# A change to a kernel

A Trainium2 kernel in raw Bass. Each change is traced through the code before it is run; then its result is given, and at the end why.

## The inputs

The reference program's inputs, by name, type and shape:

~~~text
L0_attn_x: float32 [32, 256, 128]
L0_attn_Wq: float32 [128, 128]
L0_attn_bq: float32 [128]
L0_attn_Wk: float32 [128, 128]
L0_attn_bk: float32 [128]
L0_attn_Wv: float32 [128, 128]
L0_attn_bv: float32 [128]
L0_attn_Wo: float32 [128, 128]
L0_attn_bo: float32 [128]
L0_attn_Er: float32 [256, 8]
L0_ffn_weights: float32 [128, 128]
L0_ffn_scale: float32 [128]
L0_ffn_bias: float32 [128]
L1_attn_w_qkv: float32 [128, 3072]
L1_attn_w_out: float32 [1024, 128]
L1_attn_b_out: float32 [128]
L1_attn_w_th: float32 [16, 16]
L1_ffn_gate_w: float32 [8, 128]
L1_ffn_expert_w: float32 [8, 128, 128]
L2_attn_W_qkv: float32 [384, 128]
L2_ffn_Wr: float32 [128, 16]
L2_ffn_Wg: float32 [16, 128, 64]
L2_ffn_Wu: float32 [16, 128, 64]
L2_ffn_Wd: float32 [16, 64, 128]
L2_ffn_Sg: float32 [128, 128]
L2_ffn_Su: float32 [128, 128]
L2_ffn_Sd: float32 [128, 128]
L3_attn_w_qkv: float32 [128, 384]
L3_attn_b_qkv: float32 [384]
L3_attn_w_out: float32 [128, 128]
L3_attn_b_out: float32 [128]
L3_ffn_w_gate: int32 [384, 128]
L3_ffn_w_up: int32 [384, 128]
L3_ffn_w_down: int32 [128, 384]
~~~

## The kernel

This version passes the check below. Parts that the changes do not touch are left out, as marked.

~~~python
from contextlib import ExitStack
import numpy as np
import concourse.bass as bass
from concourse import mybir
F32 = mybir.dt.float32
BF16 = mybir.dt.bfloat16
I32 = mybir.dt.int32
ALU = mybir.AluOpType
ACT = mybir.ActivationFunctionType
AX = mybir.AxisListType
P = 128
S = 256
# ... lines 13 to 62 left out
    at, cols, parts = {}, 0, []
# ... lines 64 to 67 left out
        at[name] = (cols, a.shape[1])
# ... lines 69 to 72 left out
class Signal:
    def __init__(self, nc, name, per=1):
        self.sem, self.per = nc.alloc_semaphore(name=name), per
    def at(self, t, k):
        return t * self.per + k
# ... lines 78 to 87 left out
def network(nc, ins, out):
# ... lines 89 to 92 left out
    with ctx:
# ... lines 94 to 130 left out
        with nc.cleanup_on_exit():
            stored = Signal(nc, "stored")
# ... lines 133 to 140 left out
def setup(nc, ins, g):
    wt, const, bias_row, ones_row, col, c = (g[k] for k in ("wt", "const", "bias_row", "ones_row", "col", "c"))
    bank, wqx, er_win, mix, wd2, x_all = (g[k] for k in ("bank", "wqx", "er_win", "mix", "wd2", "x_all"))
    with ExitStack() as ctx:
# ... lines 145 to 156 left out
        loaded, x_in, prepared, turned, moved, chain = (Signal(nc, n) for n in (
            "loaded", "x_in", "prepared", "turned", "moved", "chain"))
        small_ps, er_ready, shifted = (Signal(nc, n) for n in ("small_ps", "er_ready", "shifted"))
# ... lines 160 to 258 left out
                        h = par * 8 + hp
                        did(dve.tensor_copy(wqx[:, hp, 64 * par:64 * par + 64].rearrange("p (i d) -> p i d", d=DK),
                                            wt[:, WQ0:WQ0 + 1, DK * h:DK * h + DK].broadcast_to([P, 8, DK])))
                settle()
                dve.memset(half_ident[0:1, 0:1], 0.5).then_inc(moved.sem, 1)
                dve.wait_ge(small_ps.sem, 2)
                dve.tensor_copy(er_rev[:, :], bank[6][:, :]).then_inc(er_ready.sem, 1)
            @block.tensor
            def _(pe):
                pe.wait_ge(prepared.sem, 1)
                for b in range(7):
                    lo, hi = 4 * b, min(4 * b + 4, NWT)
                    for k in range(lo, hi):
                        rows = 8 if k == GW1 else P
                        last = pe.transpose(bank[b][:, (k - lo) * P:(k - lo) * P + rows], raw[0:rows, k, :],
                                            c("ident")[0:rows, 0:rows])
                    last.then_inc(turned.sem, 1)
                pe.matmul(bank[7][:, 0:HEADS], c("spread_heads")[0:HEADS, :], thT[:, :], start=True, stop=True).then_inc(small_ps.sem, 1)
                pe.wait_ge(moved.sem, 1)
                for t in range(2):
                    last = pe.matmul(bank[6][:, :], er_rep[:, t, :, :].rearrange("p h d -> p (h d)"), back[:, t, :],
                                     start=(t == 0), stop=(t == 1))
                last.then_inc(small_ps.sem, 1)
def x_tiles(g, t, n):
    return g["x_all"][:, bass.ds(t * (n * P), n * P)].rearrange("p (k d) -> p k d", d=P)
def norm_parts(nc, sb, pre, n):
    return {
        "n": n, "stats": sb(pre + "stats", [P, n, 6]), "mv": sb(pre + "mv", [P, n, 2]), "apart": sb(pre + "apart", [P, n]), "mean": sb(pre + "mean", [P, n]), "var": sb(pre + "var", [P, n]),
        "power": sb(pre + "power", [P, n]), "rstd": sb(pre + "rstd", [P, n]), "xn": sb(pre + "xn", [P, n, P]),
        "var_ready": Signal(nc, pre + "var_ready"), "rstd_ready": Signal(nc, pre + "rstd_ready"),
        "xn_ready": Signal(nc, pre + "xn_ready", n), "steps": Signal(nc, pre + "norm_steps", n + 5), "power_set": Signal(nc, pre + "power_set"),
    }
def norm_stats(dve, g, ln, t):
    n, x = ln["n"], x_tiles(g, t, ln["n"])
    ch = Chain(dve, ln["steps"], t)
    for k in range(n):
        ch.did(dve.bn_stats(ln["stats"][:, k, :], x[:, k, :]))
    ch.settle()
    ch.did(dve.tensor_tensor(ln["mv"][:, :, 0:2], ln["stats"][:, :, 1:3], ln["stats"][:, :, 4:6], ALU.add))
    ch.did(dve.tensor_tensor(ln["apart"][:, :], ln["stats"][:, :, 1], ln["stats"][:, :, 4], ALU.subtract))
    ch.settle()
    ch.did(dve.tensor_scalar(ln["mean"][:, :], ln["mv"][:, :, 0], 0.5, None, ALU.mult))
    ch.did(dve.tensor_tensor(ln["apart"][:, :], ln["apart"][:, :], ln["apart"][:, :], ALU.mult))
    ch.settle()
    ch.did(dve.scalar_tensor_tensor(out=ln["var"][:, :], in0=ln["apart"][:, :], scalar=P / 4, in1=ln["mv"][:, :, 1], op0=ALU.mult, op1=ALU.add))
    ch.settle()
    ch.end()
    dve.tensor_scalar(ln["var"][:, :], ln["var"][:, :], 1.0 / P, EPS, ALU.mult, ALU.add).then_inc(ln["var_ready"].sem, 1)
def norm_apply(dve, g, ln, t):
    n, x = ln["n"], x_tiles(g, t, ln["n"])
    dve.wait_ge(ln["rstd_ready"].sem, ln["rstd_ready"].at(t, 1))
    for k in range(n):
        dve.tensor_scalar(ln["xn"][:, k, :], x[:, k, :], ln["mean"][:, k:k + 1], ln["rstd"][:, k:k + 1],
                          ALU.subtract, ALU.mult).then_inc(ln["xn_ready"].sem, 1)
def norm_vector(dve, g, ln, t):
    norm_stats(dve, g, ln, t)
    norm_apply(dve, g, ln, t)
def norm_pool(pool, ln, t):
    pool.wait_ge(ln["var_ready"].sem, ln["var_ready"].at(t, 1))
    pool.tensor_tensor(ln["rstd"][:, :], ln["var"][:, :], ln["power"][:, :], ALU.pow).then_inc(ln["rstd_ready"].sem, 1)
def norm_pool_setup(pool, ln):
    pool.memset(ln["power"][:, :], -0.5).then_inc(ln["power_set"].sem, 1)
    pool.wait_ge(ln["power_set"].sem, 1)
def turn_tokens(pe, g, ln, ps, signal, t):
    for k in range(ln["n"]):
        pe.wait_ge(ln["xn_ready"].sem, ln["xn_ready"].at(t, k + 1))
        last = pe.transpose(ps[:, k * P:(k + 1) * P], ln["xn"][:, k, :], g["c"]("ident"))
    last.then_inc(signal.sem, 1)
def add_bias(pe, g, out, row, stop):
    return pe.matmul(out, g["ones_row"][:, :], g["bias_row"][:, row * P:(row + 1) * P], start=False, stop=stop)
def each_turn(eng, n, turn):
    if n > 1:
        with eng.Fori(0, n - 1) as t:
            turn(t, t + 1)
    turn(n - 1, None)
def ffn0(nc, g, NB, pre):
    N = 4
    with ExitStack() as ctx:
        sb = lambda name, shape, dt=F32: ctx.enter_context(nc.sbuf_tensor(name, shape, dt))
        ln = norm_parts(nc, sb, pre, N)
# ... lines 339 to 344 stand in the diff
            @block.vector
            def _(dve):
                def turn(t, nxt):
# ... lines 348 to 362 stand in the diff
            def _(pool):
                norm_pool_setup(pool, ln)
                with pool.Fori(0, turns) as t:
                    norm_pool(pool, ln, t)
            @block.scalar
            def _(act):
                with act.Fori(0, turns) as t:
                    act.wait_ge(xT_ps.sem, xT_ps.at(t, 1))
                    act.copy(xT[:, :], turned[:, :]).then_inc(xT_ready.sem, 1)
            @block.tensor
# ... lines 373 to 378 stand in the diff
                    last.then_inc(y_ps.sem, 1)
                    if nxt is not None:
                        turn_tokens(pe, g, ln, turned, xT_ps, nxt)
                turn_tokens(pe, g, ln, turned, xT_ps, 0)
                each_turn(pe, turns, turn)
def ffn1(nc, g, NB, pre):
    N, E = 4, 8
    SPREAD, OWN = 6, 4
    with ExitStack() as ctx:
        sb = lambda name, shape, dt=F32: ctx.enter_context(nc.sbuf_tensor(name, shape, dt))
        ln = norm_parts(nc, sb, pre, N)
        xT_new = sb(pre + "xT_new", [P, N * P])
        xT = sb(pre + "xT", [P, N * P])
        score = sb(pre + "score", [P, N, E])
        key = sb(pre + "key", [P, N, E])
        chosen = sb(pre + "chosen", [P, N, 2 * E])
        best = sb(pre + "best", [P, N])
        choice = sb(pre + "choice", [2 * E, N * P], BF16)
        rows = sb(pre + "rows", [2 * E, E * P], BF16)
        own = sb(pre + "own", [P, OWN, N * P])
        names = ("xT_ps", "xT_ready", "adopted", "gate_ps", "routed", "choice_ps", "choice_ready", "rows_ready", "cleared", "added")
        s = {n: Signal(nc, pre + n) for n in names}
        spread_ps, own_ready, own_used = (Signal(nc, pre + n, E) for n in ("spread_ps", "own_ready", "own_used"))
        routing = Signal(nc, pre + "routing", 6)
        misc, acc, spread_b = g["bank"][0], g["bank"][1], g["bank"][2:2 + SPREAD]
        turns = NB * 2 // N
        c = g["c"]
        with nc.Block() as block:
            @block.vector
            def _(dve):
                def route(t):
                    ch = Chain(dve, routing, t)
                    dve.wait_ge(s["gate_ps"].sem, s["gate_ps"].at(t, 1))
                    ch.did(dve.tensor_copy(score[:, :, :], misc[:, 0:N * E].rearrange("p (k e) -> p k e", e=E)))
                    ch.settle()
                    first_largest(dve, ch, score, best, key, chosen[:, :, 0:E], c("rank8"), N, E)
                    ch.end()
                    dve.nop().then_inc(s["routed"].sem, 1)
                def choice_in(t):
                    dve.wait_ge(s["choice_ps"].sem, s["choice_ps"].at(t, 1))
                    dve.tensor_copy(choice[:, :], misc[0:2 * E, :]).then_inc(s["choice_ready"].sem, 1)
                def turn(t, nxt):
                    dve.wait_ge(s["adopted"].sem, s["adopted"].at(t, 1))
                    for e in range(E):
                        dve.wait_ge(spread_ps.sem, spread_ps.at(t, e + 1))
                        if e >= OWN:
                            dve.wait_ge(own_used.sem, own_used.at(t, e - OWN + 1))
                        dve.tensor_tensor(own[:, e % OWN, :], spread_b[e % SPREAD][:, :], xT[:, :], ALU.mult).then_inc(own_ready.sem, 1)
                        if nxt is not None:
                            if e == 0:
                                norm_stats(dve, g, ln, nxt)
                            if e == 1:
                                norm_apply(dve, g, ln, nxt)
                            if e == 5:
                                route(nxt)
                    if nxt is not None:
                        choice_in(nxt)
                    dve.wait_ge(own_used.sem, own_used.at(t, E))
                    x = x_tiles(g, t, N)
                    dve.tensor_tensor(x, acc[:, :].rearrange("p (k d) -> p k d", d=P), x, ALU.add).then_inc(s["added"].sem, 1)
                dve.nop().then_inc(s["added"].sem, 1)
                dve.memset(chosen[:, :, :], 0.0).then_inc(s["cleared"].sem, 1)
                dve.tensor_copy(rows[:, :].rearrange("p (e d) -> p e d", d=P),
                                c("ident")[0:2 * E, 0:E].unsqueeze(2).broadcast_to([2 * E, E, P])).then_inc(s["rows_ready"].sem, 1)
                norm_vector(dve, g, ln, 0)
                dve.wait_ge(s["cleared"].sem, 1)
                route(0)
                choice_in(0)
                each_turn(dve, turns, turn)
            @block.gpsimd
            def _(pool):
                norm_pool_setup(pool, ln)
                with pool.Fori(0, turns) as t:
                    norm_pool(pool, ln, t)
            @block.scalar
            def _(act):
                def x_in(t):
                    act.wait_ge(s["xT_ps"].sem, s["xT_ps"].at(t, 1))
                    act.copy(xT_new[:, :], misc[:, :]).then_inc(s["xT_ready"].sem, 1)
                def adopt(t):
# ... lines 459 to 469 left out
            def _(pe):
# ... lines 471 to 484 left out
                def turn(t, nxt):
# ... lines 486 to 488 left out
                    for e in range(E):
# ... lines 490 to 498 left out
                        if nxt is not None:
                            if e == 2:
                                turn_tokens(pe, g, ln, misc, s["xT_ps"], nxt)
# ... lines 502 to 506 left out
                turn_tokens(pe, g, ln, misc, s["xT_ps"], 0)
# ... lines 508 to 523 left out
def ffn2(nc, g, NB, pre):
# ... lines 525 to 527 left out
    with ExitStack() as ctx:
        sb = lambda name, shape, dt=F32: ctx.enter_context(nc.sbuf_tensor(name, shape, dt))
        ln = norm_parts(nc, sb, pre, N)
# ... lines 531 to 549 left out
        names = ("xT_ps", "xT_ready", "adopted", "logit_ps", "shifted", "exped", "weight_ready", "split", "wT_ps", "wT_ready", "pick_ready", "cleared")
        s = {n: Signal(nc, pre + n) for n in names}
        pair_ps, tanhed, gated, hid_used = (Signal(nc, pre + n, NP) for n in ("pair_ps", "tanhed", "gated", "hid_used"))
        share_ready, hid_ready = Signal(nc, pre + "share_ready", NP - 1), Signal(nc, pre + "hid_ready", NP - 1)
        chain = Signal(nc, pre + "chain", NP)
        routing = Signal(nc, pre + "routing", 1 + 3 + 5 + 1 + 5 + 1)
        splitting = Signal(nc, pre + "splitting", 5)
        added = Signal(nc, pre + "added")
# ... lines 558 to 562 left out
        with nc.Block() as block:
            @block.vector
            def _(dve):
# ... lines 566 to 606 left out
                def turn(t, nxt):
# ... lines 608 to 610 left out
                    for j in range(NP):
# ... lines 612 to 618 left out
                        if nxt is not None:
                            if j == 0:
                                norm_stats(dve, g, ln, nxt)
                            if j == 1:
                                norm_apply(dve, g, ln, nxt)
# ... lines 624 to 639 left out
                dve.nop().then_inc(added.sem, 1)
# ... lines 641 to 666 left out
            def _(act):
                def x_in(t):
                    act.wait_ge(s["xT_ps"].sem, s["xT_ps"].at(t, 1))
# ... lines 670 to 698 left out
            def _(pe):
# ... lines 700 to 720 left out
                def turn(t, nxt):
                    pe.wait_ge(s["adopted"].sem, s["adopted"].at(t, 1))
                    pe.wait_ge(s["wT_ready"].sem, s["wT_ready"].at(t, 1))
                    for j in range(NP):
# ... lines 725 to 737 left out
                        if nxt is not None:
                            if j == 2:
                                turn_tokens(pe, g, ln, misc, s["xT_ps"], nxt)
# ... lines 741 to 747 left out
                turn_tokens(pe, g, ln, misc, s["xT_ps"], 0)
# ... lines 749 to 751 left out
def ffn3(nc, g, NB, pre):
    N, NH = 4, 3
    with ExitStack() as ctx:
        sb = lambda name, shape, dt=F32: ctx.enter_context(nc.sbuf_tensor(name, shape, dt))
        ln = norm_parts(nc, sb, pre, N)
# ... lines 757 to 759 left out
        xT_ps, xT_ready = Signal(nc, pre + "xT_ps"), Signal(nc, pre + "xT_ready")
        part_ps, tanhed, hid_ready, down_ps = (Signal(nc, pre + n, NH) for n in ("part_ps", "tanhed", "hid_ready", "down_ps"))
        chain = Signal(nc, pre + "chain", NH)
        added = Signal(nc, pre + "added")
# ... lines 764 to 766 left out
        with nc.Block() as block:
            @block.vector
            def _(dve):
                def turn(t, nxt):
                    ch = Chain(dve, chain, t)
                    for j in range(NH):
# ... lines 773 to 778 left out
                        if nxt is not None and j == 0:
                            norm_apply(dve, g, ln, nxt)
# ... lines 781 to 784 left out
                dve.nop().then_inc(added.sem, 1)
# ... lines 786 to 793 left out
            def _(act):
                def x_in(t):
                    act.wait_ge(xT_ps.sem, xT_ps.at(t, 1))
# ... lines 797 to 806 left out
            def _(pe):
                def turn(t, nxt):
# ... lines 809 to 812 left out
                    if nxt is not None:
                        turn_tokens(pe, g, ln, misc, xT_ps, nxt)
# ... lines 815 to 821 left out
                turn_tokens(pe, g, ln, misc, xT_ps, 0)
                each_turn(pe, turns, turn)
def att2(nc, g, NB, pre):
    N = 2
    with ExitStack() as ctx:
        sb = lambda name, shape, dt=F32: ctx.enter_context(nc.sbuf_tensor(name, shape, dt))
        ln = norm_parts(nc, sb, pre, N)
# ... lines 829 to 836 left out
        names = ("xT_ps", "xT_ready", "qk_ps", "qk_ready", "v_ps", "v_ready", "score_ps", "low_ready", "exped", "probT_ps", "probT_ready", "out_ps")
        s = {n: Signal(nc, pre + n, 2 if n == "exped" else 1) for n in names}
        chain = Signal(nc, pre + "chain", 3)
        turned, qk_b, v_b, score_b, probT_b, out_b = g["bank"][0:6]
        with nc.Block() as block:
            @block.vector
            def _(dve):
# ... lines 844 to 846 left out
                def turn(t, nxt):
# ... lines 848 to 850 left out
                    if nxt is not None:
                        norm_stats(dve, g, ln, nxt)
                        norm_apply(dve, g, ln, nxt)
# ... lines 854 to 873 left out
            def _(act):
                def x_in(t):
                    act.wait_ge(s["xT_ps"].sem, s["xT_ps"].at(t, 1))
# ... lines 877 to 894 left out
            def _(pe):
# ... lines 896 to 908 left out
                def turn(t, nxt):
# ... lines 910 to 914 left out
                    if nxt is not None:
                        turn_tokens(pe, g, ln, turned, s["xT_ps"], nxt)
# ... lines 917 to 925 left out
                turn_tokens(pe, g, ln, turned, s["xT_ps"], 0)
# ... lines 927 to 929 left out
def att0(nc, g, NB, pre):
    N, U, R = 2, S // 8, S // 16
    with ExitStack() as ctx:
        sb = lambda name, shape, dt=F32: ctx.enter_context(nc.sbuf_tensor(name, shape, dt))
        ln = norm_parts(nc, sb, pre, N)
# ... lines 935 to 946 left out
        s = {n: Signal(nc, pre + n) for n in ("xT_ps", "xT_ready", "proj_ps", "q_ready", "k_ready", "v_ready",
                                              "o_ps", "oT_ready", "out_ps", "cleared", "added")}
        qx_ps, qx_read, heads_ready = Signal(nc, pre + "qx_ps", 4), Signal(nc, pre + "qx_read", 4), Signal(nc, pre + "heads_ready", 4)
        score_ps, low_ready, inverted, normed, probT_ps, moved_act, moved_dve = (Signal(nc, pre + n, R) for n in (
            "score_ps", "low_ready", "inverted", "normed", "probT_ps", "moved_act", "moved_dve"))
        exped = Signal(nc, pre + "exped", 2 * R)
# ... lines 953 to 961 left out
        with nc.Block() as block:
            @block.vector
            def _(dve):
# ... lines 965 to 982 left out
                def turn(t, nxt):
                    for r in range(R + 2):
# ... lines 985 to 1002 left out
                        if nxt is not None:
                            if r == 1:
                                norm_stats(dve, g, ln, nxt)
                            if r == 2:
                                norm_apply(dve, g, ln, nxt)
# ... lines 1008 to 1042 left out
            def _(act):
                def x_in(t):
                    act.wait_ge(s["xT_ps"].sem, s["xT_ps"].at(t, 1))
# ... lines 1046 to 1077 left out
            def _(pe):
# ... lines 1079 to 1115 left out
                def turn(t, nxt):
                    scores(t, 1)
                    for r in range(R):
# ... lines 1119 to 1125 left out
                        if nxt is not None:
                            if r == 4:
                                turn_tokens(pe, g, ln, turned, s["xT_ps"], nxt)
# ... lines 1129 to 1147 left out
                turn_tokens(pe, g, ln, turned, s["xT_ps"], 0)
# ... lines 1149 to 1153 left out
def att3(nc, g, NB, pre):
    N = 2
    with ExitStack() as ctx:
        sb = lambda name, shape, dt=F32: ctx.enter_context(nc.sbuf_tensor(name, shape, dt))
        ln = norm_parts(nc, sb, pre, N)
# ... lines 1159 to 1173 left out
        s = {n: Signal(nc, pre + n) for n in ("xT_ps", "xT_ready", "qk_ps", "lin_ready", "exped", "part_ready", "swapped", "feat_ready", "swap_ps", "rot_ready",
                                              "v_ps", "v_ready", "oT_ready", "out_ps", "cleared")}
        pick_ready, q_ready = Signal(nc, pre + "pick_ready", 8), Signal(nc, pre + "q_ready", 2)
        den_ps, num_ps, logged, inverted, w_ready, w_used = (Signal(nc, pre + n, HEADS) for n in (
            "den_ps", "num_ps", "logged", "inverted", "w_ready", "w_used"))
        refined = Signal(nc, pre + "refined", 2 * HEADS)
        added = Signal(nc, pre + "added")
# ... lines 1181 to 1185 left out
        with nc.Block() as block:
            @block.vector
            def _(dve):
# ... lines 1189 to 1197 left out
                def turn(t, nxt):
                    for h in range(HEADS):
# ... lines 1200 to 1210 left out
                        if nxt is not None:
                            if h == 0:
                                norm_stats(dve, g, ln, nxt)
                            if h == 2:
                                norm_apply(dve, g, ln, nxt)
# ... lines 1216 to 1262 left out
            def _(act):
                def x_in(t):
                    act.wait_ge(s["xT_ps"].sem, s["xT_ps"].at(t, 1))
# ... lines 1266 to 1309 left out
            def _(pe):
# ... lines 1311 to 1342 left out
                def turn(t, nxt):
                    pe.wait_ge(s["v_ready"].sem, s["v_ready"].at(t, 1))
                    for h in range(HEADS):
# ... lines 1346 to 1350 left out
                        if nxt is not None:
                            if h == 3:
                                turn_tokens(pe, g, ln, turned, s["xT_ps"], nxt)
# ... lines 1354 to 1365 left out
                turn_tokens(pe, g, ln, turned, s["xT_ps"], 0)
# ... lines 1367 to 1370 left out
def att1(nc, g, NB, pre):
# ... lines 1372 to 1374 left out
    with ExitStack() as ctx:
        sb = lambda name, shape, dt=F32: ctx.enter_context(nc.sbuf_tensor(name, shape, dt))
        ln = norm_parts(nc, sb, pre, N)
# ... lines 1378 to 1389 left out
        s = {n: Signal(nc, pre + n) for n in ("xT_ps", "xT_ready", "first_ps", "first_ready", "out_ps", "cleared", "out_read")}
        q_ps, q_act, q_dve = (Signal(nc, pre + n, G // 2) for n in ("q_ps", "q_act", "q_dve"))
        k_ps, k_ready = Signal(nc, pre + "k_ps", G), Signal(nc, pre + "k_ready", G)
        v_ps, v_act, v_dve, score_ps, masked_ready, low_ready, moved_ready, exped, prob_ready, pv_ps, oT_ready = (
            Signal(nc, pre + n, B) for n in ("v_ps", "v_act", "v_dve", "score_ps", "masked_ready", "low_ready", "moved_ready",
                                             "exped", "prob_ready", "pv_ps", "oT_ready"))
        mix_ps, mixed_ready = Signal(nc, pre + "mix_ps", 2 * B), Signal(nc, pre + "mixed_ready", 2 * B)
        chain = Signal(nc, pre + "chain", 2 * B + 1)
# ... lines 1398 to 1406 left out
        with nc.Block() as block:
            @block.vector
            def _(dve):
# ... lines 1410 to 1415 left out
                def turn(t, nxt):
                    ch = Chain(dve, chain, t)
                    for b in range(B):
# ... lines 1419 to 1429 left out
                        if nxt is not None and b == 1:
                            norm_apply(dve, g, ln, nxt)
# ... lines 1432 to 1471 left out
            def _(act):
                def x_in(t):
                    act.wait_ge(s["xT_ps"].sem, s["xT_ps"].at(t, 1))
# ... lines 1475 to 1527 left out
            def _(pe):
# ... lines 1529 to 1588 left out
                def turn(t, nxt):
                    for b in range(B):
                        if b + 1 < B:
                            values_and_scores(t, b + 1)
                        if nxt is not None and b == 2:
                            turn_tokens(pe, g, ln, turned, s["xT_ps"], nxt)
# ... lines 1595 to 1617 left out
                turn_tokens(pe, g, ln, turned, s["xT_ps"], 0)
# ... lines 1619 to 1645 left out
~~~

## The check

Each version is built for the chip and then run in the instruction-level simulator with its race detector on. The run must end, and the outputs must be finite and agree with the reference within bounds. A version can fail by a data race, a semaphore race, a deadlock, NaN or inf, wrong values, a read of memory that it has not written, or a refusal by the build. The simulator fills memory that was never written with NaN and refuses most reads of bytes that still belong to an earlier tile.

## Change 1, to the kernel above

~~~diff
--- before.py
+++ after.py
@@ -339,6 +339,7 @@
         xT = sb(pre + "xT", [P, N * P])
         y = sb(pre + "y", [P, N, P])
         xT_ps, xT_ready, y_ps, chain = Signal(nc, pre + "xT_ps"), Signal(nc, pre + "xT_ready"), Signal(nc, pre + "y_ps"), Signal(nc, pre + "chain", 2)
+        bank_free = Signal(nc, pre + "bank_free")
         turned, prod = g["bank"][0], g["bank"][1]
         turns = NB * 2 // N
         with nc.Block() as block:
@@ -348,15 +349,17 @@
                     ch = Chain(dve, chain, t)
                     if nxt is not None:
                         norm_stats(dve, g, ln, nxt)
+                        dve.wait_ge(xT_ps.sem, xT_ps.at(t, 1))
+                        norm_apply(dve, g, ln, nxt)
                     dve.wait_ge(y_ps.sem, y_ps.at(t, 1))
                     ch.did(dve.tensor_scalar(y[:, :, :], prod[:, :].rearrange("p (k d) -> p k d", d=P), 100.0, -100.0, ALU.min, ALU.max))
-                    if nxt is not None:
-                        norm_apply(dve, g, ln, nxt)
                     ch.settle()
+                    dve.nop().then_inc(bank_free.sem, 1)
                     x = x_tiles(g, t, N)
                     ch.did(dve.scalar_tensor_tensor(out=x, in0=y[:, :, :], scalar=0.5, in1=x, op0=ALU.mult, op1=ALU.add))
                     ch.settle()
                     ch.end()
+                dve.nop().then_inc(bank_free.sem, 1)
                 norm_vector(dve, g, ln, 0)
                 each_turn(dve, turns, turn)
             @block.gpsimd
@@ -373,6 +376,7 @@
             def _(pe):
                 def turn(t, nxt):
                     pe.wait_ge(xT_ready.sem, xT_ready.at(t, 1))
+                    pe.wait_ge(bank_free.sem, bank_free.at(t, 1))
                     for k in range(N):
                         pe.matmul(prod[:, k * P:(k + 1) * P], xT[:, k * P:(k + 1) * P], g["wt"][:, WF0, :], start=True, stop=False)
                         last = add_bias(pe, g, prod[:, k * P:(k + 1) * P], B_F0, True)
~~~

### Trace

1. Hunks in order.
 - Hunk 1 allocates one semaphore, `bank_free`, per=1; no buffer is added.
 - Hunk 2 moves `norm_apply(dve, g, ln, nxt)` (buffer `xn`) ahead of the `y_ps` wait, behind a new wait on `xT_ps`. It adds a nop increment of `bank_free` after the clamp's settle and one before `norm_vector`.
 - Hunk 3 adds a PE wait on `bank_free` before the matmuls into `prod` (bank 1).

2. Values of `bank_free`. `at(t, k)` is `t * self.per + k`, so PE in turn t waits for t+1. The leading nop gives 1, and DVE turn t gives t+2. Turn 0 needs 1 and has it from the leading nop. Turn 1 needs 2, from DVE turn 0. The last turn T-1 needs T, from DVE turn T-2; the final increment to T+1 is unused. The counts fit.

3. Does the nop fire before the clamp has read `prod`? The PSUM page of the Trainium skill warns that a nop's increment waits only for dispatch, not completion. Here `ch.did(...)` on the clamp is followed by `ch.settle()` and then `dve.nop().then_inc(bank_free.sem, 1)`. The body of `Chain` is left out; its printed uses, such as the settles between dependent steps in `norm_stats`, have settle wait for the counted work, and `chain` has per=2 for exactly the two `did` calls left here. The nop therefore stands behind a wait for the clamp. The leading nop guards a bank that no earlier turn of this block has written.

4. Is `prod` still protected, now that `xn_ready` no longer follows the clamp? PE turn 1 could otherwise overwrite bank 1 while DVE clamps turn 0. The line `pe.wait_ge(bank_free.sem, bank_free.at(t, 1))` precedes the first matmul and requires 2 there, which comes only after the turn 0 clamp. Meanwhile PE may transpose tokens of turn 1 into `turned`, bank 0, while DVE reads bank 1: different banks, no collision.

5. May `norm_apply(nxt)` overwrite `xn` while PE still transposes the tokens of t? The DVE wait is `xT_ps` ≥ t+1. In `turn_tokens`, `last.then_inc(signal.sem, 1)` sits on the fourth transpose, and the skill states that matmuls complete in program order, so all four reads of `xn` are over. For t=0 the value 1 comes from the call before `each_turn`; for t=1 the value 2 comes from `turn_tokens(..., 1)` in PE turn 0. The overwrite is ordered.

6. With PE further ahead, can ACT overwrite `xT` while the matmuls of t read it? Formerly the transposes of nxt waited for DVE, which waited for `y_ps`. Now the path is shorter: the four matmul and bias pairs, then the transposes on the same PE queue, then `xT_ps` = t+2, then `act.copy(xT[:, :], turned[:, :])`. PE program-order completion puts the reads of `xT` before that increment. `turned` is rewritten only after PE passed `xT_ready` ≥ t+1, incremented by the ACT copy itself.

7. Statistics buffers. `norm_apply(nxt)` needs `mean` from `norm_stats(nxt)`, settled several steps earlier, and `rstd` through `rstd_ready.at(nxt, 1)`. `var` is rewritten only after the previous apply passed `rstd_ready`, so Pool has read it. Before the next `norm_stats` writes `mean`, DVE has passed the settle behind a clamp issued after the apply. The x tile of nxt is read while only tile t is updated: disjoint columns.

8. Is there a cycle? DVE turn t waits `xT_ps` t+1; for t≥1 this needs PE turn t-1 through its transposes, which need `bank_free` t and `xn_ready` 4t+4, both produced in DVE turn t-1 or earlier. PE turn t then needs `bank_free` t+1, also from DVE turn t-1. `y_ps` t+1 follows from these, and DVE clamps. The last turn has `nxt` None, so neither side expects more tokens. Every wait points backwards.

9. Could one wait be met by two increments? `xT_ps` reaches t+2 only after `xn_ready` for nxt, which DVE posts after its wait for t+1, and after `xT_ready` t+1, which ACT posts after its own. `bank_free` reaches t+2 only after `y_ps` t+1, after PE's wait. All its increments come from the DVE queue.

10. One more semaphore, `bank_free`: it likely fits, though some lines are left out.

11. Weighing. No fault was found. The riskiest new access is the early `xn` write, closed by `dve.wait_ge(xT_ps.sem, xT_ps.at(t, 1))`; reuse of `prod` is closed by the PE wait on `bank_free`. The forecast is a pass.

Verdict before the run: it passes the check (chance of passing: 91 in 100).

### Result

The version passed the check.

## Why change 1 passed

A near version failed with a data race:

~~~text
RaceCondition: Single-core race (core 0)
WRITE(ffn0_0_xn) without proper synchronization with prior op READ(ffn0_0_xn) which is PE instruction #30, but this WRITE is only synchronized with PE instructions through #29.
Prior Instruction I-398 :  PE Matmult wait:S[ffn0_0_xn_ready]>=1 out=[dt.float32@bank0_set:[[512, 128], [1, 128]]] in=[dt.float32@const_set:[[3556, 128], [1, 128]], dt.float32@ffn0_0_xn_set:[[512, 128], [1, 128]]] start_tensor_calc=True stop_tensor_calc=True is_transpose=True tile_size=(128, 128) tile_position=(0, 0) 
[cut]
~~~

From that version to this one:

~~~diff
--- before.py
+++ after.py
@@ -350,4 +350,5 @@
                     if nxt is not None:
                         norm_stats(dve, g, ln, nxt)
+                        dve.wait_ge(xT_ps.sem, xT_ps.at(t, 1))
                         norm_apply(dve, g, ln, nxt)
                     dve.wait_ge(y_ps.sem, y_ps.at(t, 1))
~~~

The change is most fragile at the early `norm_apply(dve, g, ln, nxt)`, which rewrites `xn` for the next turn while PE may still be transposing this turn's tokens out of it. The added `dve.wait_ge(xT_ps.sem, xT_ps.at(t, 1))` keeps it right: `xT_ps` is incremented by `last.then_inc(signal.sem, 1)` on the fourth transpose, and the TensorE page states that matmuls start and end in program order, so t+1 means all four reads of `xn` are done.

The near version lacks only that wait. Its message names a WRITE of `ffn0_0_xn` against PE instruction #30, a READ of `ffn0_0_xn` with `is_transpose=True`, with the write synchronized only through #29. Without the line, nothing DVE waits on covers that transpose. In the kernel before the change, `dve.wait_ge(y_ps.sem, y_ps.at(t, 1))` stood ahead of `norm_apply` and covered it, since the matmuls that raise `y_ps` follow the transposes on PE.

The other risk is `prod`: `xn_ready` now comes before the clamp, so it no longer shields bank 1. PE's wait on `bank_free` does, its nop standing after `ch.settle()`. The rule, that a reused buffer's readers must have finished before it is rewritten, comes from the message and the code.

On a chip. No chip run of this version is shown, and a pass in the simulator leaves that open.

The trace in hindsight. The forecast was right. Step 5 decided it, with steps 3 and 4 for `prod`. Step 8 says `xn_ready` 4t+4 was "produced in DVE turn t-1 or earlier" among the needs of PE turn t-1. That count is right: tokens of turn t need `xn_ready.at(t, 4)` = 4t+4, from DVE turn t-1. The counts of `bank_free` recount: PE turn t needs t+1, DVE turn t leaves t+2. Step 3 rests on the left-out body of `Chain`, inferred from printed uses; the pass supports that reading in the simulator. Step 10's total counts the printed Signals only; the build accepted the kernel.

To carry over. When a buffer's rewrite is moved ahead of an existing wait, check which earlier reads that wait covered, and that something ahead of the rewrite, such as a new wait, still covers all of them; do the same for any buffer the moved signal used to shield.
